# Expert weight and bias prefetch in the MoE feed-forward stage: load ordering on the sync queue and its completion semaphores

A Trainium2 kernel in raw Bass, reviewed for correctness before it was run.

## The reference

~~~python
import numpy as np
import jax
import jax.numpy as jnp
def _softmax(x, axis=-1):
    return jax.nn.softmax(x, axis=axis)
def _gelu(x):
    return jax.nn.gelu(x, approximate=True)
def _silu(x):
    return jax.nn.silu(x)
def _sigmoid(x):
    return jax.nn.sigmoid(x)
def _layernorm(x, axis=-1, eps=1e-05):
    m = jnp.mean(x, axis=axis, keepdims=True)
    v = jnp.var(x, axis=axis, keepdims=True)
    return (x - m) / jnp.sqrt(v + eps)
def _scatter_add(tgt, idx, src, axis=0):
    return tgt.at[idx].add(src)
def _segment_sum(src, seg, n):
    return jax.ops.segment_sum(src, seg, n)
kernel_name = 'mk_hybrid_d1_jaxref_r4_9f74d3'
def setup_inputs(seed: int=0):
    np.random.seed(seed)
    _w = jnp.asarray
    def _L0_attn_a_setup():
        import jax, jax.numpy as jnp
        import numpy as np
        B, T, D = (2, 512, 256)
        H = 16
        DH = D // H
        EPS = 1e-06
        def _feature_map(x):
            return jax.nn.elu(x) + 1.0
        key = jax.random.key(seed)
        ks = jax.random.split(key, 9)
        s = 0.02
        return {'x': jax.random.normal(ks[0], (B, T, D), dtype=jnp.float32), 'Wq': jax.random.normal(ks[1], (D, D), dtype=jnp.float32) * s, 'bq': jnp.zeros((D,), dtype=jnp.float32), 'Wk': jax.random.normal(ks[2], (D, D), dtype=jnp.float32) * s, 'bk': jnp.zeros((D,), dtype=jnp.float32), 'Wv': jax.random.normal(ks[3], (D, D), dtype=jnp.float32) * s, 'bv': jnp.zeros((D,), dtype=jnp.float32), 'Wo': jax.random.normal(ks[4], (D, D), dtype=jnp.float32) * s, 'bo': jnp.zeros((D,), dtype=jnp.float32)}
    _L0_attn_a_in = _L0_attn_a_setup()
    def _L0_attn_b_setup():
        import jax, jax.numpy as jnp
        import numpy as np
        HEADS = 16
        NUM_LANDMARKS = 64
        PINV_ITERS = 6
        D_MODEL = 256
        def _moore_penrose_pinv(x, num_iters):
            m = x.shape[-1]
            I = jnp.eye(m, dtype=x.dtype)
            V = x
            for _ in range(num_iters):
                KV = x @ V
                V = 0.25 * V @ (13.0 * I - KV @ (15.0 * I - KV @ (7.0 * I - KV)))
            return V
        key = jax.random.key(seed)
        k1, k2, k3 = jax.random.split(key, 3)
        b, n, d = (4, 1024, D_MODEL)
        hidden_states = jax.random.normal(k1, (b, n, d), dtype=jnp.float32)
        Wqkv = jax.random.normal(k2, (d, 3 * d), dtype=jnp.float32) * 0.02
        bqkv = jnp.zeros((3 * d,), dtype=jnp.float32)
        Wout = jax.random.normal(k3, (d, d), dtype=jnp.float32) * 0.02
        bout = jnp.zeros((d,), dtype=jnp.float32)
        return {'hidden_states': hidden_states, 'Wqkv': Wqkv, 'bqkv': bqkv, 'Wout': Wout, 'bout': bout}
    _L0_attn_b_in = _L0_attn_b_setup()
    def _L0_ffn_setup():
        import math
        import jax, jax.numpy as jnp
        import numpy as np
        NUM_EXPERTS = 16
        TOP_K = 2
        CAPACITY_FACTOR = 1.25
        key = jax.random.key(seed)
        k1, k2, k3, k4 = jax.random.split(key, 4)
        d, dff, E = (256, 1024, NUM_EXPERTS)
        x = jax.random.normal(k1, (4, 512, d), dtype=jnp.float32)
        router_w = jax.random.normal(k2, (E, d), dtype=jnp.float32) * d ** (-0.5)
        router_b = jnp.zeros((E,), dtype=jnp.float32)
        w1 = jax.random.normal(k3, (E, d, dff), dtype=jnp.float32) * 0.02
        b1 = jnp.zeros((E, dff), dtype=jnp.float32)
        w2 = jax.random.normal(k4, (E, dff, d), dtype=jnp.float32) * 0.02
        b2 = jnp.zeros((E, d), dtype=jnp.float32)
        return {'x': x, 'router_w': router_w, 'router_b': router_b, 'w1': w1, 'b1': b1, 'w2': w2, 'b2': b2}
    _L0_ffn_in = _L0_ffn_setup()
    _d = {'L0_attn_a_x': _L0_attn_a_in['x'], 'L0_attn_a_Wq': _L0_attn_a_in['Wq'], 'L0_attn_a_bq': _L0_attn_a_in['bq'], 'L0_attn_a_Wk': _L0_attn_a_in['Wk'], 'L0_attn_a_bk': _L0_attn_a_in['bk'], 'L0_attn_a_Wv': _L0_attn_a_in['Wv'], 'L0_attn_a_bv': _L0_attn_a_in['bv'], 'L0_attn_a_Wo': _L0_attn_a_in['Wo'], 'L0_attn_a_bo': _L0_attn_a_in['bo'], 'L0_attn_b_Wqkv': _L0_attn_b_in['Wqkv'], 'L0_attn_b_bqkv': _L0_attn_b_in['bqkv'], 'L0_attn_b_Wout': _L0_attn_b_in['Wout'], 'L0_attn_b_bout': _L0_attn_b_in['bout'], 'L0_ffn_router_w': _L0_ffn_in['router_w'], 'L0_ffn_router_b': _L0_ffn_in['router_b'], 'L0_ffn_w1': _L0_ffn_in['w1'], 'L0_ffn_b1': _L0_ffn_in['b1'], 'L0_ffn_w2': _L0_ffn_in['w2'], 'L0_ffn_b2': _L0_ffn_in['b2']}
    _x0 = _d['L0_attn_a_x']
    _d['L0_attn_a_x'] = jax.random.normal(jax.random.fold_in(jax.random.key(seed), 1), (4, 1024, 256), dtype=_x0.dtype)
    del _x0
    return _d
def reference(L0_attn_a_x, L0_attn_a_Wq, L0_attn_a_bq, L0_attn_a_Wk, L0_attn_a_bk, L0_attn_a_Wv, L0_attn_a_bv, L0_attn_a_Wo, L0_attn_a_bo, L0_attn_b_Wqkv, L0_attn_b_bqkv, L0_attn_b_Wout, L0_attn_b_bout, L0_ffn_router_w, L0_ffn_router_b, L0_ffn_w1, L0_ffn_b1, L0_ffn_w2, L0_ffn_b2):
    def _L0_attn_a_ref(x, Wq, bq, Wk, bk, Wv, bv, Wo, bo):
        import jax, jax.numpy as jnp
        import numpy as np
        B, T, D = (2, 512, 256)
        H = 16
        DH = D // H
        EPS = 1e-06
        def _feature_map(x):
            return jax.nn.elu(x) + 1.0
        b, t, d = x.shape
        q = (x @ Wq.T + bq).reshape(b, t, H, DH).transpose(0, 2, 1, 3)
        k = (x @ Wk.T + bk).reshape(b, t, H, DH).transpose(0, 2, 1, 3)
        v = (x @ Wv.T + bv).reshape(b, t, H, DH).transpose(0, 2, 1, 3)
        q = _feature_map(q)
        k = _feature_map(k)
        kv = jnp.einsum('bhtd,bhte->bhtde', k, v)
        kv_cum = jnp.cumsum(kv, axis=2)
        numerator = jnp.einsum('bhtd,bhtde->bhte', q, kv_cum)
        k_cum = jnp.cumsum(k, axis=2)
        denominator = jnp.einsum('bhtd,bhtd->bht', q, k_cum)
        denominator = jnp.maximum(denominator, EPS)[..., None]
        out = numerator / denominator
        out = out.transpose(0, 2, 1, 3).reshape(b, t, d)
        return out @ Wo.T + bo
    def _L0_attn_b_ref(hidden_states, Wqkv, bqkv, Wout, bout):
        import jax, jax.numpy as jnp
        import numpy as np
        HEADS = 16
        NUM_LANDMARKS = 64
        PINV_ITERS = 6
        D_MODEL = 256
        def _moore_penrose_pinv(x, num_iters):
            m = x.shape[-1]
            I = jnp.eye(m, dtype=x.dtype)
            V = x
            for _ in range(num_iters):
                KV = x @ V
                V = 0.25 * V @ (13.0 * I - KV @ (15.0 * I - KV @ (7.0 * I - KV)))
            return V
        b, n, d = hidden_states.shape
        h, m = (HEADS, NUM_LANDMARKS)
        dh = d // h
        scale = 1.0 / np.sqrt(dh).astype(np.float32)
        l = n // m
        qkv = hidden_states @ Wqkv + bqkv
        q, k, v = jnp.split(qkv, 3, axis=-1)
        def to_heads(t):
            return t.reshape(b, n, h, dh).transpose(0, 2, 1, 3)
        q, k, v = (to_heads(q), to_heads(k), to_heads(v))
        q = q * scale
        q_l = q.reshape(b, h, m, l, dh).mean(axis=3)
        k_l = k.reshape(b, h, m, l, dh).mean(axis=3)
        sim1 = jnp.einsum('bhid,bhjd->bhij', q, k_l)
        sim2 = jnp.einsum('bhid,bhjd->bhij', q_l, k_l)
        sim3 = jnp.einsum('bhid,bhjd->bhij', q_l, k)
        attn1 = jax.nn.softmax(sim1, axis=-1)
        attn2 = jax.nn.softmax(sim2, axis=-1)
        attn3 = jax.nn.softmax(sim3, axis=-1)
        attn2_inv = _moore_penrose_pinv(attn2, PINV_ITERS)
        out = attn1 @ (attn2_inv @ (attn3 @ v))
        out = out.transpose(0, 2, 1, 3).reshape(b, n, d)
        out = out @ Wout + bout
        return out
    def _L0_ffn_ref(x, router_w, router_b, w1, b1, w2, b2):
        import math
        import jax, jax.numpy as jnp
        import numpy as np
        NUM_EXPERTS = 16
        TOP_K = 2
        CAPACITY_FACTOR = 1.25
        E, k = (NUM_EXPERTS, TOP_K)
        B, S, d = x.shape
        tokens = B * S
        capacity = max(1, int(math.ceil(CAPACITY_FACTOR * tokens * k / E)))
        x2d = x.reshape(tokens, d)
        logits = x2d @ router_w.T + router_b
        vals, idx = jax.lax.top_k(logits, k)
        gates = jax.nn.softmax(vals, axis=-1)
        flat_e = idx.reshape(-1)
        oh = (flat_e[:, None] == jnp.arange(E)[None, :]).astype(jnp.int32)
        pos = jnp.take_along_axis(jnp.cumsum(oh, axis=0) - 1, flat_e[:, None], axis=1)[:, 0]
        kept = pos < capacity
        kept2 = kept.reshape(tokens, k)
        denom = jnp.sum(gates * kept2, axis=-1, keepdims=True)
        gates = jnp.where(kept2, gates / (denom + 1e-09), 0.0)
        slot = flat_e * capacity + pos
        slot_safe = jnp.where(kept, slot, E * capacity)
        x_rep = jnp.repeat(x2d, k, axis=0)
        buf = jnp.zeros((E * capacity + 1, d), x.dtype).at[slot_safe].set(x_rep)
        packed = buf[:E * capacity].reshape(E, capacity, d)
        h = jax.nn.gelu(jnp.einsum('ecd,edf->ecf', packed, w1) + b1[:, None, :], approximate=False)
        expert_out = jnp.einsum('ecf,efd->ecd', h, w2) + b2[:, None, :]
        eflat = expert_out.reshape(E * capacity, d)
        gathered = eflat[jnp.clip(slot, 0, E * capacity - 1)]
        w = (gates.reshape(-1) * kept.astype(x.dtype))[:, None]
        out = (gathered * w).reshape(tokens, k, d).sum(axis=1)
        return out.reshape(B, S, d)
    x = L0_attn_a_x
    x = x + _L0_attn_a_ref(_layernorm(x, axis=-1), L0_attn_a_Wq, L0_attn_a_bq, L0_attn_a_Wk, L0_attn_a_bk, L0_attn_a_Wv, L0_attn_a_bv, L0_attn_a_Wo, L0_attn_a_bo)
    x = x + _L0_ffn_ref(_layernorm(x, axis=-1), L0_ffn_router_w, L0_ffn_router_b, L0_ffn_w1, L0_ffn_b1, L0_ffn_w2, L0_ffn_b2)
    x = x + _L0_attn_b_ref(_layernorm(x, axis=-1), L0_attn_b_Wqkv, L0_attn_b_bqkv, L0_attn_b_Wout, L0_attn_b_bout)
    x = x + _L0_ffn_ref(_layernorm(x, axis=-1), L0_ffn_router_w, L0_ffn_router_b, L0_ffn_w1, L0_ffn_b1, L0_ffn_w2, L0_ffn_b2)
    return x
_drawn_inputs = setup_inputs
def setup_inputs(seed=0):
    import zlib
    import numpy as np
    out = dict(_drawn_inputs(seed))
    spreads = {'L0_attn_a_bq': (0.0, 0.8),
     'L0_attn_a_bk': (0.0, 0.8),
     'L0_attn_a_bv': (0.0, 0.1),
     'L0_attn_a_bo': (0.0, 0.1),
     'L0_attn_b_bqkv': (0.0, 0.1),
     'L0_attn_b_bout': (0.0, 0.1),
     'L0_ffn_router_b': (0.0, 0.1),
     'L0_ffn_b1': (0.0, 0.1),
     'L0_ffn_b2': (0.0, 0.1)}
    factors = {'L0_attn_a_Wq': 8.0, 'L0_attn_a_Wk': 8.0, 'L0_attn_a_Wv': 3.839, 'L0_attn_b_Wqkv': 3.226}
    for name, (base, spread) in spreads.items():
        noise = np.random.default_rng([zlib.crc32(name.encode()), seed]).standard_normal(out[name].shape)
        drawn = base * np.exp(spread * noise) if base else spread * noise
        out[name] = jnp.asarray(drawn.astype(out[name].dtype))
    for name, factor in factors.items():
        out[name] = (out[name] * factor).astype(out[name].dtype)
    return out
~~~

## The kernel before

This version passed the check below.

Parts that the change does not touch are left out, as marked.

~~~python
from contextlib import ExitStack
import concourse.bass as bass
import numpy as np
from concourse import mybir
F32 = mybir.dt.float32
BF16 = mybir.dt.bfloat16
F32R = mybir.dt.float32r
I32 = mybir.dt.int32
ALU = mybir.AluOpType
ACT = mybir.ActivationFunctionType
AX_X = mybir.AxisListType.X
AX_XY = mybir.AxisListType.XY
P = 128
LN_EPS = 1e-5
DEN_EPS = 1e-6
C_IDENT = 0
C_CAUSAL = 128
C_HEAD8 = 256
C_BLOCK = 264
C_KEEP = 536
C_STRICT = 568
C_IOTA = 696
C_EYE7 = 712
C_TRASH = 904
C_WIDTH = 968
# ... lines 26 to 54 left out
class Buffers:
    def __init__(self, nc, stack):
        self.nc, self.stack = nc, stack
    def sb(self, name, shape, dt=F32):
        return self.stack.enter_context(self.nc.sbuf_tensor(name, shape, dt))
    def ps(self, name, shape=(P, 512), dt=F32):
        return self.stack.enter_context(self.nc.psum_tensor(name, list(shape), dt))
    def sem(self, name):
        return self.stack.enter_context(self.nc.semaphore(name))
# ... lines 64 to 70 left out
def linear_attention(nc, core, x_in, wqkT, wvT, woT, bqk, bv, bo, rwT, rb, logits):
    x, xn_all, cst, NT = core.x, core.xn, core.cst, core.NT
    NH, DH = 16, 16
    KD = 2
    LX, LA, LB, LC, LD = 0, 1, 2, 3, 4
    with ExitStack() as stack:
        B = Buffers(nc, stack)
# ... lines 78 to 148 left out
        N_LOADS = 9
        with nc.Block() as block:
            @block.sync
            def _(sp):
# ... lines 153 to 161 left out
                sp.dma_start(bias_qk[:, :], bqk.rearrange("(g p) -> p g", p=P), allow_slow_non_contiguous=True).then_inc(loaded, 16)
                sp.dma_start(bias_v[:, :], bv[None, :].to_broadcast([P, 256])).then_inc(loaded, 16)
                sp.dma_start(bias_o[:, :], bo[None, :].to_broadcast([P, 256])).then_inc(loaded, 16)
                sp.dma_start(bias_r[:, :], rb[None, :].to_broadcast([P, 16])).then_inc(loaded, 16)
                sp.wait_ge(zero_made, 1)
                slots = core.NE * core.CAP
                sp.dma_start(core.slots_dram[0:slots, :].rearrange("(p a b) d -> p a (b d)", p=P, b=10),
                             zero[:, :].unsqueeze(1).to_broadcast([P, slots // P // 10, 2560])).then_inc(core.zeroed, 16)
            @block.gpsimd
            def _(pool):
# ... lines 172 to 177 left out
                def step(it, par, live):
# ... lines 179 to 187 left out
                    if live(LA):
# ... lines 189 to 192 left out
                        for half in range(2):
                            ins = pool.tensor_tensor(
                                qbd[:, q, half, :, :],
                                phi[:, q, half:half + 1, :].to_broadcast([P, 8, P]),
                                cst[:, C_HEAD8:C_HEAD8 + 8].unsqueeze(2).to_broadcast([P, 8, P]), ALU.mult)
                        ins.then_inc(qbd_ready, 1)
                    if live(LC):
# ... lines 200 to 331 left out
            def _(dve):
# ... lines 333 to 343 left out
                def step(it, par, live):
                    if live(LX):
                        variance(x[:, it, :], stats[:, par, :], mv[:, par, :], ln_chain, 3 * it)
                    if live(LB):
                        i = it - LB
                        for g in range(4):
                            at_least(dve, s_psum, 4 * i + g + 1)
                            at_least(dve, o_psum, i)
                            dve.tensor_tensor(sc[:, 4 * g:4 * g + 4, :],
                                              b_s[g % 2][:, :].rearrange("p (h t) -> p h t", h=4),
                                              cst[:, C_CAUSAL:C_CAUSAL + P].unsqueeze(1).to_broadcast([P, 4, P]),
                                              ALU.mult).then_inc(s_ready, 1)
                    if live(LA):
# ... lines 357 to 379 left out
                    if live(LB):
# ... lines 381 to 388 left out
                        dve.tensor_tensor(o[:, q, :].rearrange("p (h e) -> p h e", h=NH), ops[:, :, 0:DH],
                                          rec[:, :].unsqueeze(2).to_broadcast([P, NH, DH]), ALU.mult).then_inc(o_ready, 1)
                    if live(LC):
                        i, q = it - LC, (par + LC) % 2
# ... lines 393 to 401 left out
                    if live(LB):
                        i, q = it - LB, (par + LB) % 2
                        keep = cst[:, bass.ds(i + C_KEEP, 1)]
                        at_least(dve, st_psum, i + 1)
                        dve.scalar_tensor_tensor(stmp[:, :], b_st[:, 0:272], keep, cst[:, C_BLOCK:C_BLOCK + 272],
# ... lines 407 to 412 left out
def route_and_dispatch(nc, core, logits, name, call):
    NT, NE, CAP = core.NT, core.NE, core.CAP
    SLOTS = NE * CAP
    cst, xn = core.cst, core.xn
    with ExitStack() as stack:
        B = Buffers(nc, stack)
# ... lines 419 to 435 left out
        counts = core.bank[0]
        chain = core.shared.sem("r_chain")
        gap_ready = core.shared.sem("r_gap_ready")
        exp_ready = core.shared.sem("r_exp_ready")
        hot_ready = core.shared.sem("r_hot_ready")
        counts_psum = core.shared.sem("r_counts_psum")
        slots_ready = core.shared.sem("r_slots_ready")
        scattered = core.shared.sem("r_scattered")
        with nc.Block() as block:
            @block.vector
            def _(dve):
                CHAIN = 30
                n = [CHAIN * call]
                def link(ins):
                    n[0] += 1
                    ins.then_inc(chain, 1)
                    dve.wait_ge(chain, n[0])
                iota = cst[:, C_IOTA:C_IOTA + NE].unsqueeze(1).to_broadcast(wide)
                dve.tensor_copy(strict[:, :], cst[:, C_STRICT:C_STRICT + P])
                dve.memset(ones[:, :], 1.0)
                dve.memset(hot_pad[:, 0:NE], 0.0)
                scores = logits[:, :, :]
                for r in range(2):
                    link(dve.tensor_reduce(top[:, r, :], scores, AX_X, ALU.max))
                    link(dve.tensor_tensor(eq[:, :, :], scores, top[:, r, :].unsqueeze(2).to_broadcast(wide), ALU.is_equal))
                    link(dve.scalar_tensor_tensor(key[:, :, :], eq[:, :, :], -float(NE), iota, ALU.mult, ALU.add))
                    link(dve.tensor_reduce(which[:, r, :], key[:, :, :], AX_X, ALU.min))
                    link(dve.tensor_tensor(hot[:, r, :, :], key[:, :, :], which[:, r, :].unsqueeze(2).to_broadcast(wide), ALU.is_equal))
                    if r == 0:
                        link(dve.scalar_tensor_tensor(rest[:, :, :], hot[:, 0, :, :], -3.0e38, scores, ALU.mult, ALU.add))
                        scores = rest[:, :, :]
                link(dve.tensor_tensor(hot_sum.rearrange("p (t e) -> p t e", e=NE), hot[:, 0, :, :], hot[:, 1, :, :], ALU.add))
                dve.tensor_tensor(tmp[:, 0, :], top[:, 1, :], top[:, 0, :], ALU.subtract).then_inc(gap_ready, 1)
                dve.wait_ge(exp_ready, call + 1)
                link(dve.tensor_scalar(total[:, :], tmp[:, 1, :], 1.0, None, ALU.add))
                link(dve.reciprocal(gate[:, 0, :], total[:, :]))
                link(dve.tensor_tensor(gate[:, 1, :], gate[:, 0, :], tmp[:, 1, :], ALU.mult))
                dve.wait_ge(counts_psum, call + 1)
                for r in range(2):
                    link(dve.tensor_tensor(key[:, :, :], hot[:, r, :, :], counts[:, 0:NT * NE].rearrange("p (t e) -> p t e", e=NE), ALU.mult))
                    link(dve.tensor_reduce(pos[:, r, :], key[:, :, :], AX_X, ALU.add))
                link(dve.tensor_scalar(kept[:, :, :], pos[:, :, :], float(CAP), None, ALU.is_lt))
                link(dve.scalar_tensor_tensor(pos[:, :, :], which[:, :, :], float(CAP), pos[:, :, :], ALU.mult, ALU.add))
                trash = cst[:, C_TRASH:C_TRASH + 2 * NT].rearrange("p (r t) -> p r t", r=2)
                link(dve.tensor_tensor(tmp[:, :, :], pos[:, :, :], trash, ALU.subtract))
                link(dve.tensor_tensor(tmp[:, :, :], tmp[:, :, :], kept[:, :, :], ALU.mult))
                link(dve.tensor_tensor(tmp[:, :, :], tmp[:, :, :], trash, ALU.add))
                dve.tensor_scalar(scatter_at[:, :].rearrange("p (r t) -> p r t", r=2), tmp[:, :, :], float(SLOTS), None,
                                  ALU.add).then_inc(slots_ready, 1)
                link(dve.scalar_tensor_tensor(core.gather_at[:, :].rearrange("p (r t) -> p r t", r=2), pos[:, :, :],
                                              float(SLOTS), kept[:, :, :], ALU.add, ALU.mult))
                link(dve.tensor_tensor(gate[:, :, :], gate[:, :, :], kept[:, :, :], ALU.mult))
                link(dve.tensor_tensor(total[:, :], gate[:, 0, :], gate[:, 1, :], ALU.add))
                link(dve.tensor_scalar(total[:, :], total[:, :], 1e-9, None, ALU.add))
                link(dve.reciprocal(total[:, :], total[:, :]))
                link(dve.tensor_tensor(core.weight[:, :, :], gate[:, :, :], total[:, :].unsqueeze(1).to_broadcast([P, 2, NT]), ALU.mult))
                assert n[0] == CHAIN * (call + 1)
            @block.scalar
            def _(act):
                act.wait_ge(gap_ready, call + 1)
                act.activation(tmp[:, 1, :], tmp[:, 0, :], ACT.Exp).then_inc(exp_ready, 1)
            @block.tensor
            def _(pe):
                pe.wait_ge(gap_ready, call + 1)
                pe.matmul(counts[:, 0:NT * NE], strict[:, :], hot_sum, start=True, stop=False)
                for back in range(2, NT):
                    pe.matmul(counts[:, NE * back:NE * NT], ones[:, :], hot_pad[:, NE:NE + NE * (NT - back)],
                              start=False, stop=False, skip_group_check=True)
                pe.matmul(counts[:, 0:NE * NT], ones[:, :], hot_pad[:, 0:NE * NT], start=False, stop=True).then_inc(counts_psum, 1)
            @block.gpsimd
            def _(pool):
                pool.wait_ge(core.zeroed, 16)
                pool.wait_ge(slots_ready, call + 1)
                for j in range(2 * NT):
                    pool.indirect_dma_start(
                        out=core.slots_dram[:, :], out_offset=bass.IndirectOffsetOnAxis(ap=scatter_at[:, j:j + 1], axis=0),
                        in_=xn[:, j % NT, :], in_offset=None).then_inc(scattered, 16)
                pool.wait_ge(scattered, 16 * 2 * NT * (call + 1))
def experts(nc, core, w1, b1, w2, b2, name, call):
    NE, CAP = core.NE, core.CAP
    D, F = w1.shape[1], w1.shape[2]
    KD, KF, TS = D // P, F // P, CAP // P
    HALF = CAP // 2
    LT, LM = 0, 1
    BEFORE = NE * call
    with ExitStack() as stack:
        B = Buffers(nc, stack)
        w1b = B.sb(name + "e_w1", [P, KD, F])
        w1_high = B.sb(name + "e_w1_high", [P, KD, F], F32R)
        w1_low = B.sb(name + "e_w1_low", [P, KD, F], F32R)
        w2b = B.sb(name + "e_w2", [P, KF, D])
        w2_high = B.sb(name + "e_w2_high", [P, KF, D], F32R)
        w2_low = B.sb(name + "e_w2_low", [P, KF, D], F32R)
        b1b = B.sb(name + "e_b1", [P, 2, KF])
        b2b = B.sb(name + "e_b2", [P, 2, D])
        tok = B.sb(name + "e_tok", [P, 2, TS, D])
        tokT_high = B.sb(name + "e_tokT_high", [P, 2, KD, CAP], F32R)
        tokT_low = B.sb(name + "e_tokT_low", [P, 2, KD, CAP], F32R)
        RING = 4
        h = B.sb(name + "e_h", [P, RING, CAP])
        hT_high = B.sb(name + "e_hT_high", [P, KF, CAP], F32R)
        hT_low = B.sb(name + "e_hT_low", [P, KF, CAP], F32R)
        y = B.sb(name + "e_y", [P, 2, TS, D])
        psum, bank = core.psum, core.bank
        w1_loaded = core.shared.sem("e_w1_loaded")
        w2_loaded = core.shared.sem("e_w2_loaded")
        tok_loaded = [core.shared.sem(f"e_tok_loaded{u}") for u in range(2)]
        w1_halved = core.shared.sem("e_w1_halved")
        w1_split = core.shared.sem("e_w1_split")
        w2_halved = core.shared.sem("e_w2_halved")
        w2_split = core.shared.sem("e_w2_split")
        tokT_psum = core.shared.sem("e_tokT_psum")
        tokT_chain = core.shared.sem("e_tokT_chain")
        tokT_ready = core.shared.sem("e_tokT_ready")
        h_psum = core.shared.sem("e_h_psum")
        h_made = core.shared.sem("e_h_made")
        h_high = core.shared.sem("e_h_high")
        h_split = core.shared.sem("e_h_split")
        y_psum = core.shared.sem("e_y_psum")
        y_ready = core.shared.sem("e_y_ready")
        y_stored = [core.shared.sem(f"e_y_stored{u}") for u in range(2)]
        ident = core.cst[:, C_IDENT:C_IDENT + P]
        T_AFTER = [1, 3, 5]
        T_GROUPS = [(6, [(0, 0, 4)]), (7, [(1, 0, 4)]), (6, [(0, 4, TS - 4), (1, 4, TS - 4)])]
        def turns(eng, depth, step):
            first = 2
            for it in range(first):
                step(it, it % 2, it // 2, lambda lag, it=it: 0 <= it - lag < NE)
            with eng.Fori(first // 2, NE // 2) as turn:
                for u in range(2):
                    step(2 * turn + u, u, turn, lambda lag: True)
            for it in range(NE, NE + depth):
                step(it, it % 2, it // 2, lambda lag, it=it: 0 <= it - lag < NE)
        with nc.Block() as block:
            @block.sync
            def _(sp):
                def step(it, u, turn, live):
                    if live(0):
                        e, g = it, it + BEFORE
                        at_least(sp, tokT_psum, 3 * (g - 1))
                        sp.dma_start(tok[:, u, :, :], core.slots_dram[bass.ds(e * CAP, CAP), :].rearrange("(p t) d -> p t d", t=TS)).then_inc(tok_loaded[u], 16)
                        at_least(sp, h_made, KF * (g - 1))
                        at_least(sp, w1_split, g)
                        sp.dma_start(w1b[:, :, :], w1[bass.ds(e, 1), :, :].rearrange("o (k p) f -> p (o k) f", p=P)).then_inc(w1_loaded, 16)
                        sp.dma_start(b1b[:, u, :], b1[bass.ds(e, 1), :, :].rearrange("o p c -> (o p) c")).then_inc(w1_loaded, 16)
                        at_least(sp, y_ready, TS * (g - 1))
                        at_least(sp, w2_split, g)
                        sp.dma_start(w2b[:, :, :], w2[bass.ds(e, 1), :, :].rearrange("o (c p) d -> p (o c) d", p=P)).then_inc(w2_loaded, 16)
                        sp.dma_start(b2b[:, u, :], b2[bass.ds(e, 1), :].to_broadcast([P, D])).then_inc(w2_loaded, 16)
                    if live(2):
                        e, g = it - 2, it - 2 + BEFORE
                        at_least(sp, y_ready, TS * (g + 1))
                        sp.dma_start(core.expert_out[bass.ds(e * CAP, CAP), :].rearrange("(p t) d -> p t d", t=TS), y[:, u, :, :]).then_inc(y_stored[u], 16)
                turns(sp, 2, step)
                for u in range(2):
                    sp.wait_ge(y_stored[u], 16 * (NE // 2) * (call + 1))
            @block.gpsimd
            def _(pool):
                def step(it, u, turn, live):
                    e, g = it, it + BEFORE
                    pool.wait_ge(w1_halved, g + 1)
                    pool.tensor_tensor(w1_low[:, :, :], w1b[:, :, :], w1_high[:, :, :].bitcast(F32), ALU.subtract).then_inc(w1_split, 1)
                    pool.wait_ge(w2_halved, g + 1)
                    pool.tensor_tensor(w2_low[:, :, :], w2b[:, :, :], w2_high[:, :, :].bitcast(F32), ALU.subtract).then_inc(w2_split, 1)
                turns(pool, 0, step)
            @block.tensor
            def _(pe):
                def transposes(g, u, turn, n):
                    b, runs = T_GROUPS[n]
                    if n == 0:
                        pe.wait_ge(tok_loaded[u], 16 * ((turn + BEFORE // 2) + 1))
                    at_least(pe, tokT_ready, 3 * g + n - 1 if n != 1 else 3 * g - 1)
                    at = 0
                    for k, t0, m in runs:
                        for t in range(t0, t0 + m):
                            ins = pe.transpose(bank[b][:, at:at + P], tok[:, u, t, P * k:P * k + P], ident)
                            at += P
                    ins.then_inc(tokT_psum, 1)
                def step(it, u, turn, live):
                    if not live(LM):
                        for n in range(3):
                            transposes(it + BEFORE, u, turn, n)
                        return
                    e, g, v = it - LM, it - LM + BEFORE, 1 - u
                    pe.wait_ge(w1_split, g + 1)
                    pe.wait_ge(tokT_ready, 3 * (g + 1))
                    for c in range(KF):
                        at_least(pe, h_made, KF * g + c - 1)
                        f = slice(P * c, P * c + P)
                        for half in range(2):
                            s = slice(HALF * half, HALF * half + HALF)
                            for k in range(KD):
                                out = bank[2 * (c % 2) + half][:, 0:HALF]
                                high, low = w1_high[:, k, f], w1_low[:, k, f]
                                pe.matmul(out, high, tokT_high[:, v, k, s], start=(k == 0), stop=False)
                                pe.matmul(out, high, tokT_low[:, v, k, s], start=False, stop=False)
                                ins = pe.matmul(out, low, tokT_high[:, v, k, s], start=False, stop=(k == KD - 1))
                        ins.then_inc(h_psum, 1)
                        if live(LT) and c in T_AFTER:
                            transposes(it + BEFORE, u, turn, T_AFTER.index(c))
                    pe.wait_ge(w2_split, g + 1)
                    def product(t, chunks):
                        s = slice(P * t, P * t + P)
                        for c in chunks:
                            if t == 0 or c == KF - 1:
                                pe.wait_ge(h_split, KF * g + c + 1)
                            out = bank[4 + t % 2][:, 0:D]
                            high, low = hT_high[:, c, s], hT_low[:, c, s]
                            pe.matmul(out, high, w2_high[:, c, :], start=(c == 0), stop=False)
                            pe.matmul(out, high, w2_low[:, c, :], start=False, stop=False)
                            ins = pe.matmul(out, low, w2_high[:, c, :], start=False, stop=(c == KF - 1))
                        return ins
                    at_least(pe, y_ready, TS * g)
                    for t in range(2):
                        product(t, range(KF - 1))
                    for t in range(2):
                        product(t, [KF - 1]).then_inc(y_psum, 1)
                    for t in range(2, TS):
                        at_least(pe, y_ready, TS * g + t - 1)
                        product(t, range(KF)).then_inc(y_psum, 1)
                turns(pe, 1, step)
            @block.scalar
            def _(act):
                def step(it, u, turn, live):
                    if live(LM):
                        e, g, v = it - LM, it - LM + BEFORE, 1 - u
                        act.wait_ge(w2_loaded, 32 * (g + 1))
                        at_least(act, y_psum, TS * g)
                        act.activation(w2_high[:, :, :], w2b[:, :, :], ACT.Copy).then_inc(w2_halved, 1)
                        for c in range(KF + 1):
                            if c < KF:
                                act.wait_ge(h_psum, KF * g + c + 1)
                                at_least(act, h_split, KF * g + c - RING + 1)
                                act.activation(h[:, c % RING, :].rearrange("p (a b) -> p a b", a=2), psum[:, 2 * (c % 2):2 * (c % 2) + 2, 0:HALF],
                                               ACT.Gelu, bias=b1b[:, v, c:c + 1]).then_inc(h_made, 1)
                            if c >= 1:
                                act.wait_ge(h_made, KF * g + c)
                                act.activation(hT_high[:, c - 1, :], h[:, (c - 1) % RING, :], ACT.Copy).then_inc(h_high, 1)
                    if live(0):
                        e, g = it, it + BEFORE
                        act.wait_ge(w1_loaded, 32 * (g + 1))
                        at_least(act, h_psum, KF * g)
                        act.activation(w1_high[:, :, :], w1b[:, :, :], ACT.Copy).then_inc(w1_halved, 1)
                turns(act, 1, step)
            @block.vector
            def _(dve):
                def transposed(g, u, n):
                    b, runs = T_GROUPS[n]
                    dve.wait_ge(tokT_psum, 3 * g + n + 1)
                    k0, t0, m = runs[0]
                    if len(runs) == 1:
                        at, src = (slice(None), u, k0, slice(P * t0, P * (t0 + m))), bank[b][:, 0:P * m]
                    else:
                        at = (slice(None), u, slice(None), slice(P * t0, P * (t0 + m)))
                        src = bank[b][:, 0:KD * P * m].rearrange("p (k s) -> p k s", k=KD)
                    dve.tensor_copy(tokT_high[at], src).then_inc(tokT_chain, 1)
                    dve.wait_ge(tokT_chain, 3 * g + n + 1)
                    dve.tensor_tensor(tokT_low[at], src, tokT_high[at].bitcast(F32), ALU.subtract).then_inc(tokT_ready, 1)
                def step(it, u, turn, live):
                    if not live(LM):
                        for n in range(3):
                            transposed(it + BEFORE, u, n)
                    else:
                        e, g = it - LM, it - LM + BEFORE
                        for c in range(KF):
                            dve.wait_ge(h_high, KF * g + c + 1)
                            dve.tensor_tensor(hT_low[:, c, :], h[:, c % RING, :], hT_high[:, c, :].bitcast(F32), ALU.subtract).then_inc(h_split, 1)
                            if live(LT) and c in T_AFTER:
                                transposed(it + BEFORE, u, T_AFTER.index(c))
                    if live(LM):
                        e, g, v = it - LM, it - LM + BEFORE, 1 - u
                        before = turn - 1 if u == 0 else turn
                        at_least(dve, y_stored[v], 16 * (before + BEFORE // 2))
                        for t in range(TS):
                            dve.wait_ge(y_psum, TS * g + t + 1)
                            dve.tensor_tensor(y[:, v, t, :], bank[4 + t % 2][:, 0:D], b2b[:, v, :], ALU.add).then_inc(y_ready, 1)
                turns(dve, 1, step)
def combine(nc, core, out, name, call):
    NT, x = core.NT, core.x
    R = 4
    with ExitStack() as stack:
        B = Buffers(nc, stack)
        rows = B.sb(name + "c_rows", [P, R, 2, 256])
        fetched = [core.shared.sem(f"c_fetched{u}") for u in range(R)]
        added = core.shared.sem("c_added")
        stored = core.shared.sem("c_stored")
        with nc.Block() as block:
            @block.gpsimd
            def _(pool):
                for i in range(NT):
                    if i >= R:
                        pool.wait_ge(added, 2 * (i - R + 1) + 2 * NT * call)
                    for r in range(2):
                        pool.indirect_dma_start(
                            out=rows[:, i % R, r, :], out_offset=None, in_=core.expert_out[:, :],
                            in_offset=bass.IndirectOffsetOnAxis(ap=core.gather_at[:, r * NT + i:r * NT + i + 1], axis=0),
                        ).then_inc(fetched[i % R], 16)
            @block.vector
            def _(dve):
                with dve.Fori(0, NT // R) as turn:
                    for u in range(R):
                        i = R * turn + u
                        dve.wait_ge(fetched[u], 32 * (turn + 1 + NT // R * call))
                        for r in range(2):
                            if r == 1:
                                dve.wait_ge(added, 2 * i + 1 + 2 * NT * call)
                            dve.scalar_tensor_tensor(x[:, i, :], rows[:, u, r, :], core.weight[:, r, bass.ds(i, 1)], x[:, i, :],
                                                     ALU.mult, ALU.add).then_inc(added, 1)
            if out is not None:
                @block.sync
                def _(sp):
                    with sp.Fori(0, NT // R) as turn:
                        sp.wait_ge(added, 2 * R * (turn + 1) + 2 * NT * call)
                        sp.dma_start(out[bass.ds(turn * R * P, R * P), :].rearrange("(t p) d -> p t d", p=P),
                                     x[:, bass.ds(turn * R, R), :]).then_inc(stored, 16)
                    sp.wait_ge(stored, 16 * (NT // R))
def nystrom_attention(nc, core, wqkT, wvT, woT, bqk, bv, bo, rwT, rb, logits):
    x, xn_all, cst, NT = core.x, core.xn, core.cst, core.NT
    KD, BT = 2, 8
    NB = NT // BT
    PR = 8
    ITERS = 6
    SIM1, SIM2, SIM3 = 1.0 / 64, 1.0 / 1024, 1.0 / 64
    with ExitStack() as stack:
        B = Buffers(nc, stack)
        wqk = B.sb("n_wqk", [P, KD, 512])
        wv = B.sb("n_wv", [P, KD, 256])
        wo = B.sb("n_wo", [P, KD, 256])
        rw = B.sb("n_rw", [P, KD, 16])
        bias_qk = B.sb("n_bias_qk", [P, 4])
        bias_v = B.sb("n_bias_v", [P, 256])
        bias_o = B.sb("n_bias_o", [P, 256])
        bias_r = B.sb("n_bias_r", [P, 16])
        tick = B.sb("n_tick", [P, 2])
        stats = B.sb("n_stats", [P, 6])
        mv = B.sb("n_mv", [P, 2])
        rstd = B.sb("n_rstd", [P, 1])
        xln = B.sb("n_xln", [P, 2, 256])
        xlnT = B.sb("n_xlnT", [P, 2, KD, P])
        q_next = B.sb("n_q_next", [P, KD, BT * P])
        qT = B.sb("n_qT", [P, KD, BT * P])
        kT = B.sb("n_kT", [P, KD, BT * P])
        v = B.sb("n_v", [P, BT, 256])
        q_sum = B.sb("n_q_sum", [P, KD, 64])
        k_sum = B.sb("n_k_sum", [P, KD, 64])
        q_blk = B.sb("n_q_blk", [P, KD, 8, 64])
        k_blk = B.sb("n_k_blk", [P, KD, 8, 64])
        e3 = B.sb("n_e3", [P, 2, BT * P])
        e3T = B.sb("n_e3T", [P, 2, BT, P])
        max3 = B.sb("n_max3", [P, PR])
        neg3 = B.sb("n_neg3", [P, PR])
        sum3 = B.sb("n_sum3", [P, PR])
        rec3 = B.sb("n_rec3", [P, PR])
# ... lines 789 to 817 left out
        S = {name: B.sem("n_" + name) for name in names}
        ident = cst[:, C_IDENT:C_IDENT + P]
        eye = [cst[:, C_EYE7 + 64 * n:C_EYE7 + 64 * n + 64].unsqueeze(1).to_broadcast([P, 4, 64]) for n in range(3)]
        TOP, LOW = slice(0, 64), slice(64, P)
        X_PER, Y_PER = 1 + 3 * ITERS - 1, 1 + ITERS
# ... lines 823 to 854 left out
        with nc.Block() as block:
            @block.sync
            def _(sp):
                for dst, src in ((wqk, wqkT), (wv, wvT), (wo, woT), (rw, rwT)):
                    sp.dma_start(dst[:, :, :], src.rearrange("(k p) n -> p k n", p=P)).then_inc(S["loaded"], 16)
                sp.dma_start(bias_qk[:, :], bqk.rearrange("(g p) -> p g", p=P), allow_slow_non_contiguous=True).then_inc(S["loaded"], 16)
                sp.dma_start(bias_v[:, :], bv[None, :].to_broadcast([P, 256])).then_inc(S["loaded"], 16)
                sp.dma_start(bias_o[:, :], bo[None, :].to_broadcast([P, 256])).then_inc(S["loaded"], 16)
                sp.dma_start(bias_r[:, :], rb[None, :].to_broadcast([P, 16])).then_inc(S["loaded"], 16)
            @block.gpsimd
            def _(pool):
# ... lines 866 to 875 left out
                def pairs(b):
# ... lines 877 to 879 left out
                    for k in range(KD):
                        ins = pool.tensor_tensor(k_blk[:, k, :, :], k_sum[:, k:k + 1, :].to_broadcast([P, 8, 64]),
                                                 cst[:, C_HEAD8:C_HEAD8 + 8].unsqueeze(2).to_broadcast([P, 8, 64]), ALU.mult)
                    ins.then_inc(S["k_blk_ready"], 1)
                    pool.tensor_copy(qT[:, :, :], q_next[:, :, :]).then_inc(S["q_moved"], 1)
# ... lines 885 to 1116 left out
            def _(dve):
# ... lines 1118 to 1145 left out
                def pairs(b):
                    dve.wait_ge(S["sums_ready"], 2 * BT * b + 2 * BT)
                    at_least(dve, S["s3_psum"], PR * b)
                    for k in range(KD):
                        ins = dve.tensor_tensor(q_blk[:, k, :, :], q_sum[:, k:k + 1, :].to_broadcast([P, 8, 64]),
                                                cst[:, C_HEAD8:C_HEAD8 + 8].unsqueeze(2).to_broadcast([P, 8, 64]), ALU.mult)
                    ins.then_inc(S["q_blk_ready"], 1)
                    s2_ps = bank[7][:, :].rearrange("p (a c) -> p a c", a=PR)
                    dve.wait_ge(S["s2_psum"], b + 1)
                    dve.tensor_reduce(max2[:, :], s2_ps, AX_X, ALU.max).then_inc(S["s2_chain"], 1)
                    dve.wait_ge(S["s2_chain"], 3 * b + 1)
                    dve.tensor_tensor(s2[:, :, :], s2_ps, max2[:, :].unsqueeze(2).to_broadcast([P, PR, 64]), ALU.subtract).then_inc(S["s2_shifted"], 1)
                    for step in range(PR + 1):
                        if step < PR:
# ... lines 1160 to 1170 left out
                        if step == 2:
# ... lines 1172 to 1175 left out
                            dve.wait_ge(S["s2_chain"], 3 * b + 3)
                            rec2 = max2[:, :].unsqueeze(2).to_broadcast([P, PR, 64])
                            dve.tensor_tensor(pw[:, :, 0:64], s2[:, :, :], rec2, ALU.mult)
                            dve.tensor_tensor(p_blk[TOP, :, 0:64], s2[TOP, :, :], rec2[TOP], ALU.mult)
# ... lines 1180 to 1184 left out
                    b3 = bank[6][:, 0:256].rearrange("p (a c) -> p a c", a=PR)
                    r3 = rec3[:, :].unsqueeze(2).to_broadcast([P, PR, 16])
                    dve.tensor_tensor(pw[TOP, :, 64:80], b3[TOP, :, 0:16], r3[TOP], ALU.mult)
                    dve.tensor_tensor(pw[LOW, :, 64:80], b3[LOW, :, 16:32], r3[LOW], ALU.mult).then_inc(S["w_ready"], 1)
# ... lines 1189 to 1210 left out
                def rows(b):
                    for step in range(BT + 3):
                        if step < BT:
                            for half in range(2):
# ... lines 1215 to 1219 left out
                                at_least(dve, S["e1_ready"], 2 * BT * b + max(2 * step + half - 1, 0))
                                dve.tensor_tensor(s1[:, half, :, :], s_ps, max1[:, half, :].unsqueeze(2).to_broadcast([P, 8, 64]),
                                                  ALU.subtract).then_inc(S["s1_shifted"], 1)
                        if 0 <= step - 1 < BT:
# ... lines 1224 to 1235 left out
                        if 0 <= step - 1 < BT:
# ... lines 1237 to 1242 left out
                            dve.tensor_tensor(o[:, u, :].rearrange("p (h e) -> p h e", h=16), ops[:, :, 0:16],
                                              den[:, :].unsqueeze(2).to_broadcast([P, 16, 16]), ALU.mult).then_inc(S["o_ready"], 1)
                        if 0 <= step - 2 < BT:
                            i, u = BT * b + step - 2, step % 2
# ... lines 1247 to 1257 left out
def build_program(nc, a, out):
    with ExitStack() as stack:
        B = Buffers(nc, stack)
# ... lines 1261 to 1272 left out
        core.slots_dram = nc.dram_tensor("slots_dram", [slots + spare, 256], F32, kind="Internal").ap()
        core.expert_out = nc.dram_tensor("expert_out", [slots, 256], F32, kind="Internal").ap()
        core.zeroed = B.sem("zeroed")
        core.shared = Shared(B)
        with ExitStack() as tokens:
            core.xn = Buffers(nc, tokens).sb("xn_tokens_a", [P, core.NT, 256])
            linear_attention(nc, core, a["x"], a["a_wqkT"], a["a_wvT"], a["a_woT"], a["a_bqk"], a["a_bv"], a["a_bo"],
                             a["rwT"], a["rb"], logits)
            route_and_dispatch(nc, core, logits, "f_", 0)
        experts(nc, core, a["w1"], a["b1"], a["w2"], a["b2"], "f_", 0)
        combine(nc, core, None, "f_", 0)
        with ExitStack() as tokens:
# ... lines 1285 to 1287 left out
            route_and_dispatch(nc, core, logits, "g_", 1)
        experts(nc, core, a["w1"], a["b1"], a["w2"], a["b2"], "g_", 1)
        combine(nc, core, out, "g_", 1)
def kernel(**inputs):
# ... lines 1292 to 1295 left out
    arrays = {
# ... lines 1297 to 1308 left out
        "w2": z["ffn_w2"],
        "b2": z["ffn_b2"],
        "n_wqk": wqkv[:, :512],
        "n_wv": wqkv[:, 512:],
# ... lines 1313 to 1319 left out
    aps = {k: nc.dram_tensor("in_" + k, v.shape, mybir.dt.from_np(v.dtype), kind="ExternalInput").ap() for k, v in arrays.items()}
    out = nc.dram_tensor("out", [4096, 256], F32, kind="ExternalOutput").ap()
# ... lines 1322 to 1325 left out
~~~

## The change

The change lets the sync queue prefetch the next expert's weights with fewer waits. The first-layer loads no longer wait on `h_made`, because `w1_split` already stands behind the Gelus that last read the bias slot. The second-layer bias gets its own pair of semaphores, `b2_loaded[u]`, one per buffer half, and is issued ahead of the `w2_split` wait. ScalarE then waits only for the `w2b` weights, while VectorE waits for the bias where it adds it.

~~~diff
--- before.py
+++ after.py
@@ -538,8 +538,9 @@
         y = B.sb(name + "e_y", [P, 2, TS, D])
         psum, bank = core.psum, core.bank
         w1_loaded = core.shared.sem("e_w1_loaded")
         w2_loaded = core.shared.sem("e_w2_loaded")
+        b2_loaded = [core.shared.sem(f"e_b2_loaded{u}") for u in range(2)]
         tok_loaded = [core.shared.sem(f"e_tok_loaded{u}") for u in range(2)]
         w1_halved = core.shared.sem("e_w1_halved")
         w1_split = core.shared.sem("e_w1_split")
         w2_halved = core.shared.sem("e_w2_halved")
@@ -573,16 +574,15 @@
                     if live(0):
                         e, g = it, it + BEFORE
                         at_least(sp, tokT_psum, 3 * (g - 1))
                         sp.dma_start(tok[:, u, :, :], core.slots_dram[bass.ds(e * CAP, CAP), :].rearrange("(p t) d -> p t d", t=TS)).then_inc(tok_loaded[u], 16)
-                        at_least(sp, h_made, KF * (g - 1))
                         at_least(sp, w1_split, g)
                         sp.dma_start(w1b[:, :, :], w1[bass.ds(e, 1), :, :].rearrange("o (k p) f -> p (o k) f", p=P)).then_inc(w1_loaded, 16)
                         sp.dma_start(b1b[:, u, :], b1[bass.ds(e, 1), :, :].rearrange("o p c -> (o p) c")).then_inc(w1_loaded, 16)
                         at_least(sp, y_ready, TS * (g - 1))
+                        sp.dma_start(b2b[:, u, :], b2[bass.ds(e, 1), :].to_broadcast([P, D])).then_inc(b2_loaded[u], 16)
                         at_least(sp, w2_split, g)
                         sp.dma_start(w2b[:, :, :], w2[bass.ds(e, 1), :, :].rearrange("o (c p) d -> p (o c) d", p=P)).then_inc(w2_loaded, 16)
-                        sp.dma_start(b2b[:, u, :], b2[bass.ds(e, 1), :].to_broadcast([P, D])).then_inc(w2_loaded, 16)
                     if live(2):
                         e, g = it - 2, it - 2 + BEFORE
                         at_least(sp, y_ready, TS * (g + 1))
                         sp.dma_start(core.expert_out[bass.ds(e * CAP, CAP), :].rearrange("(p t) d -> p t d", t=TS), y[:, u, :, :]).then_inc(y_stored[u], 16)
@@ -658,9 +658,9 @@
             def _(act):
                 def step(it, u, turn, live):
                     if live(LM):
                         e, g, v = it - LM, it - LM + BEFORE, 1 - u
-                        act.wait_ge(w2_loaded, 32 * (g + 1))
+                        act.wait_ge(w2_loaded, 16 * (g + 1))
                         at_least(act, y_psum, TS * g)
                         act.activation(w2_high[:, :, :], w2b[:, :, :], ACT.Copy).then_inc(w2_halved, 1)
                         for c in range(KF + 1):
                             if c < KF:
@@ -705,8 +705,9 @@
                     if live(LM):
                         e, g, v = it - LM, it - LM + BEFORE, 1 - u
                         before = turn - 1 if u == 0 else turn
                         at_least(dve, y_stored[v], 16 * (before + BEFORE // 2))
+                        dve.wait_ge(b2_loaded[v], 16 * (before + 1 + BEFORE // 2))
                         for t in range(TS):
                             dve.wait_ge(y_psum, TS * g + t + 1)
                             dve.tensor_tensor(y[:, v, t, :], bank[4 + t % 2][:, 0:D], b2b[:, v, :], ALU.add).then_inc(y_ready, 1)
                 turns(dve, 1, step)
~~~

## The check

The check is the build for the chip, then a run in the instruction-level simulator with its race detector on. The run must end, and the outputs must be finite and agree with the reference within bounds. The ways it can end:

A. it passes
B. a data race: two accesses to the same memory (SBUF, PSUM or DRAM) that nothing orders, a PSUM bank conflict among them
C. a semaphore race: a wait that different increments can meet, or an increment or clear that is not ordered with a wait and can change what the wait sees
D. deadlock or hang: instructions wait on each other for ever, whether the build finds the cycle, the simulator stops, or the run times out
E. NaN or inf turns up in an output or on the way
F. wrong values: finite, but they differ from the reference by more than the check allows
G. a read of memory that was never written or still holds another tile's data, or an access out of bounds
H. the build refuses the kernel: no space, an operand or instruction that the hardware rules do not allow, or a check of the builder such as low-precision accumulation
I. the chip stops the program with an error

## The review, before the run

Sizes used below: NE = 16, CAP = 640, TS = 5, KF = 8. `BEFORE` is 0 in the first call and 16 in the second.

**`b1b` after the `h_made` wait is gone (least trusted place).** The load for expert e overwrites `b1b[:, u, :]`, last read by the Gelus of expert e-2. The remaining guard is `at_least(sp, w1_split, g)`.
- `w1_split` = g means Pool finished `w1_low` for expert g-1, which required `pool.wait_ge(w1_halved, g)`.
- ScalarE makes that increment in the `live(0)` half of step e-1. In program order this follows the whole `live(LM)` half, which runs the Gelus of expert e-2.
- In that loop c = KF executes `act.wait_ge(h_made, KF * g + c)`, so ScalarE has seen all eight Gelus of e-2 complete before it issues the `w1_high` copy.
- The chain is Gelu, `h_made`, `w1_halved`, `w1_split`, DMA. It is closed, and it implies the removed threshold KF*(g-1).

The old code already relied on the same transitive path: ScalarE's read of `w1b` reaches the sync queue only through Pool's `w1_split`.

**`w1b` and `w1_loaded`.** Both readers of `w1b` are behind `w1_split`. Each expert still adds 32. Expert g+1's loads cannot start until ScalarE has passed the wait for 32*(g+1), so no later increment can meet an earlier wait.

**`b2b` write after read.** Slot u was last read by the `y` adds of expert g-2. `at_least(sp, y_ready, TS * (g - 1))` covers experts through g-2 and still precedes the moved DMA.

**`b2b` read after write.** VectorE now waits `16 * (before + 1 + BEFORE // 2)` on `b2_loaded[v]`.
- it = 1: e = 0, v = 0, before = 0, wait 16; one load has been made on that half.
- it = 2: u = 0, turn = 1, e = 1, v = 1, before = 0, wait 16; correct.
- it = 3: e = 2, v = 0, before = 1, wait 32; loads 0 and 2.
- it = 16: u = 0, turn = 8, e = 15, v = 1, before = 7, wait 128; eight loads.
- Second call: BEFORE // 2 adds 8 loads, which is 128 per half. The first call leaves exactly 128 on each.

The next load on a half is behind `y_ready` of the expert whose adds follow this wait, so one half never has two loads in flight. As the Trainium skill's "DMA: Bandwidth & Descriptors" warns, two in-flight DMAs sharing a semaphore can satisfy a wait early; the split into two semaphores avoids that.

**`w2_loaded`.** One DMA per expert adds 16, and the sole waiter was changed to `16 * (g + 1)`. Expert g+1's `w2b` load is behind `w2_split` >= g+1, which follows both reads of `w2b` and ScalarE's wait. The bias was formerly covered by that ScalarE wait; no other reader of `b2b` exists.

**Deadlock.** The bias load of expert e needs `w1_split` = e, `y_ready` = 5(e-1) and the earlier token-load guard. All of these come from work on experts e-1 or older. VectorE waits for that bias only in its step e+1. The load moved earlier past `w2_split`, and one wait was removed, so no cycle appears.

**Loop values.** `before` is already used in a register expression in the adjacent `y_stored` wait. Adding a constant is the same form, and `combine` passes such expressions straight to `wait_ge`.

**Resources.** Two semaphores are added through `core.shared`, with the same names in both calls. The visible expert, routing and combine semaphores total a few dozen against the 256 on the core, of which some are reserved. No SBUF or PSUM allocation changes.

**Shapes and numerics.** The `b2b` DMA is unchanged apart from its place and semaphore. No arithmetic, bank or accumulation flag changes.

Remaining doubt is in unseen helpers (`at_least`, `Shared`) and how the detector follows a three-engine chain.

Chances: A 93%, B 3%, C 1.5%, D 1%, E 0.2%, F 0.5%, G 0.3%, H 0.4%, I 0.1%.

Forecast: A

## The result

The version passed the check.

## An earlier try

An earlier version of this change failed with a semaphore race:

~~~text
SemaphoreRace: SP (I-1643) increments semaphore 145:e_w2_loaded from 32 to 48 and is not ordered after Activation (I-2891)'s wait for it >= 32, which can be met by SP (I-1637) (incremented it to 16), SP (I-1638) (incremented it to 32) and also by SP (I-1638) (incremented it to 32) and this update: on hardware the wait may pass after either.
~~~

From that version to this one:

~~~diff
--- before.py
+++ after.py
@@ -533,18 +533,19 @@
         tokT_low = B.sb(name + "e_tokT_low", [P, 2, KD, CAP], F32R)
         RING = 4
         h = B.sb(name + "e_h", [P, RING, CAP])
         hT_high = B.sb(name + "e_hT_high", [P, KF, CAP], F32R)
         hT_low = B.sb(name + "e_hT_low", [P, KF, CAP], F32R)
         y = B.sb(name + "e_y", [P, 2, TS, D])
         psum, bank = core.psum, core.bank
         w1_loaded = core.shared.sem("e_w1_loaded")
         w2_loaded = core.shared.sem("e_w2_loaded")
+        b2_loaded = [core.shared.sem(f"e_b2_loaded{u}") for u in range(2)]
         tok_loaded = [core.shared.sem(f"e_tok_loaded{u}") for u in range(2)]
         w1_halved = core.shared.sem("e_w1_halved")
         w1_split = core.shared.sem("e_w1_split")
         w2_halved = core.shared.sem("e_w2_halved")
         w2_split = core.shared.sem("e_w2_split")
         tokT_psum = core.shared.sem("e_tokT_psum")
         tokT_chain = core.shared.sem("e_tokT_chain")
         tokT_ready = core.shared.sem("e_tokT_ready")
         h_psum = core.shared.sem("e_h_psum")
@@ -572,19 +573,19 @@
                 def step(it, u, turn, live):
                     if live(0):
                         e, g = it, it + BEFORE
                         at_least(sp, tokT_psum, 3 * (g - 1))
                         sp.dma_start(tok[:, u, :, :], core.slots_dram[bass.ds(e * CAP, CAP), :].rearrange("(p t) d -> p t d", t=TS)).then_inc(tok_loaded[u], 16)
                         at_least(sp, w1_split, g)
                         sp.dma_start(w1b[:, :, :], w1[bass.ds(e, 1), :, :].rearrange("o (k p) f -> p (o k) f", p=P)).then_inc(w1_loaded, 16)
                         sp.dma_start(b1b[:, u, :], b1[bass.ds(e, 1), :, :].rearrange("o p c -> (o p) c")).then_inc(w1_loaded, 16)
                         at_least(sp, y_ready, TS * (g - 1))
-                        sp.dma_start(b2b[:, u, :], b2[bass.ds(e, 1), :].to_broadcast([P, D])).then_inc(w2_loaded, 16)
+                        sp.dma_start(b2b[:, u, :], b2[bass.ds(e, 1), :].to_broadcast([P, D])).then_inc(b2_loaded[u], 16)
                         at_least(sp, w2_split, g)
                         sp.dma_start(w2b[:, :, :], w2[bass.ds(e, 1), :, :].rearrange("o (c p) d -> p (o c) d", p=P)).then_inc(w2_loaded, 16)
                     if live(2):
                         e, g = it - 2, it - 2 + BEFORE
                         at_least(sp, y_ready, TS * (g + 1))
                         sp.dma_start(core.expert_out[bass.ds(e * CAP, CAP), :].rearrange("(p t) d -> p t d", t=TS), y[:, u, :, :]).then_inc(y_stored[u], 16)
                 turns(sp, 2, step)
                 for u in range(2):
                     sp.wait_ge(y_stored[u], 16 * (NE // 2) * (call + 1))
@@ -652,19 +653,19 @@
                     for t in range(2, TS):
                         at_least(pe, y_ready, TS * g + t - 1)
                         product(t, range(KF)).then_inc(y_psum, 1)
                 turns(pe, 1, step)
             @block.scalar
             def _(act):
                 def step(it, u, turn, live):
                     if live(LM):
                         e, g, v = it - LM, it - LM + BEFORE, 1 - u
-                        act.wait_ge(w2_loaded, 32 * (g + 1))
+                        act.wait_ge(w2_loaded, 16 * (g + 1))
                         at_least(act, y_psum, TS * g)
                         act.activation(w2_high[:, :, :], w2b[:, :, :], ACT.Copy).then_inc(w2_halved, 1)
                         for c in range(KF + 1):
                             if c < KF:
                                 act.wait_ge(h_psum, KF * g + c + 1)
                                 at_least(act, h_split, KF * g + c - RING + 1)
                                 act.activation(h[:, c % RING, :].rearrange("p (a b) -> p a b", a=2), psum[:, 2 * (c % 2):2 * (c % 2) + 2, 0:HALF],
                                                ACT.Gelu, bias=b1b[:, v, c:c + 1]).then_inc(h_made, 1)
                             if c >= 1:
@@ -699,18 +700,19 @@
                         for c in range(KF):
                             dve.wait_ge(h_high, KF * g + c + 1)
                             dve.tensor_tensor(hT_low[:, c, :], h[:, c % RING, :], hT_high[:, c, :].bitcast(F32), ALU.subtract).then_inc(h_split, 1)
                             if live(LT) and c in T_AFTER:
                                 transposed(it + BEFORE, u, T_AFTER.index(c))
                     if live(LM):
                         e, g, v = it - LM, it - LM + BEFORE, 1 - u
                         before = turn - 1 if u == 0 else turn
                         at_least(dve, y_stored[v], 16 * (before + BEFORE // 2))
+                        dve.wait_ge(b2_loaded[v], 16 * (before + 1 + BEFORE // 2))
                         for t in range(TS):
                             dve.wait_ge(y_psum, TS * g + t + 1)
                             dve.tensor_tensor(y[:, v, t, :], bank[4 + t % 2][:, 0:D], b2b[:, v, :], ALU.add).then_inc(y_ready, 1)
                 turns(dve, 1, step)
 def combine(nc, core, out, name, call):
     NT, x = core.NT, core.x
     R = 4
     with ExitStack() as stack:
         B = Buffers(nc, stack)
~~~

## Which parts matter

Each of these was run through the same check:

- the change without its part at lines 582 to 584 (from `at_least(sp, w2_split, g)`) of the kernel before: failed with a semaphore race ("SemaphoreRace: Activation (I-2891) waits for semaphore $145 e_w2_loaded >= 16, which can be met by SP (I-1637) (incremented it to 16) and also by SP (I-1638) (incremented it to 32): on hardware the wait may pass after either.")
- the change without its part at lines 662 to 662 (from `act.wait_ge(w2_loaded, 32 * (g + 1))`) of the kernel before: deadlocked ("DeadlockException: Deadlock detected! / simulate(): machine quiescent with 64 timeline(s) still parked — deadlock: /   core 0 I-11255: parked on DeviceAcquire { device: Engine { engine: Activation, component: WAIT_STAGE }, role: OTHER, parts: DeviceParts { mask: 65535, mode: 0 } }")

## Why

**The counts on `w2_loaded`.** In this version the only DMA that raises it is the `w2b` load, by 16 per expert, and ScalarE waits `act.wait_ge(w2_loaded, 16 * (g + 1))`. The next `w2b` load stands behind `at_least(sp, w2_split, g)`. Pool raises `w2_split` only after `w2_halved`, and ScalarE raises `w2_halved` after that very wait. So no later increment can help to meet an earlier wait.

The earlier try shows what this separation buys. There the bias load had already moved above the `w2_split` wait but still raised `w2_loaded`. The first two increments, to 16 and 32, are expert 0's `b2b` and `w2b`. The third, `increments semaphore 145:e_w2_loaded from 32 to 48`, is therefore expert 1's bias.

That load needed `w1_split` to reach 1, which follows ScalarE's step 0. ScalarE's first wait on `w2_loaded` comes only in step 1, so nothing ordered the two. The detector said that the wait for 32 could be met with this update in place of an intended one. By the same arithmetic, the two biases alone reach 32 without the weights; the message does not list that pair.

**Increment and threshold must change together.** Two runs with a part left out show this.
- With the load order and increments of lines 582 to 584 unchanged, both loads raise `w2_loaded` while ScalarE waits for 16. Either load can meet that wait, and the detector reported exactly this pair.
- With the old threshold `32 * (g + 1)`, the run deadlocked. In code order, ScalarE's wait for expert 0 stands before the `w2_high` copy that raises `w2_halved`. Only `w2b` of expert 0 has raised the semaphore, to 16. The next 16 comes from expert 1's `w2b`, behind `w2_split` at 1, which needs that copy. ScalarE thus waits for SP, SP for Pool, and Pool for ScalarE.

**The bias itself.** ScalarE's wait used to cover `b2b` on its way to VectorE. Now VectorE waits itself: `dve.wait_ge(b2_loaded[v], 16 * (before + 1 + BEFORE // 2))`. At step 1 this is 16; at step 16 of the first call it is 128, after eight loads on the half. The next load on the same half waits for `y_ready` at the end of the adds that follow this wait, so a half has one load in flight. That guard, `at_least(sp, y_ready, TS * (g - 1))`, also keeps the new bias from overwriting one still being read.

A single semaphore for both halves would lose this: of VectorE's adds, expert e+1's load waits for none later than those of expert e-1, so it could be in flight during expert e's wait (not run). Leaving out VectorE's wait would leave the bias with no wait of its own (not run).

**The dropped `h_made` wait.** The load into `b1b[:, u, :]` for expert e overwrites what the Gelus of e-2 read. In ScalarE's step e-1, the pass with c = KF runs `act.wait_ge(h_made, KF * g + c)`, with g counting expert e-2. This equals the removed threshold for e. Only afterwards does the step raise `w1_halved`, Pool then raises `w1_split`, and SP waits for it. This cover rests on the `w1_high` copy standing after the Gelu loop in `step`.

**What is not settled.** No run varied the `h_made` wait or VectorE's wait alone. Those two places rest on reading the code and on the pass of the whole version.

## On a chip

The pass does not show whether loading the bias earlier saves any time on a chip; nothing shown bears on that.

## The review in hindsight

The forecast was right. The deciding step for the semaphores is "One DMA per expert adds 16, and the sole waiter was changed to `16 * (g + 1)`", followed by the chain through `w2_split`. The runs confirm both halves of it: the old increments gave a semaphore race, the old threshold a deadlock.

The `b1b` trace was also sound. It found the `h_made` wait at c = KF, which gives the same threshold as the removed line.

One thing was left unsaid. The warning about two in-flight DMAs on one semaphore was applied only to the two halves of `b2_loaded`. The review did not ask what would happen if the moved bias load had stayed on `w2_loaded`, which is where the earlier try failed. This did not affect the verdict, because the `w2_loaded` paragraph closes that path for the version under review.

## What to carry to other kernels

When a DMA moves above a wait, look at its completion semaphore as well as its buffer: the wait it jumped may have been what kept its increment from meeting another engine's earlier wait. If that order is gone, give the load its own semaphore, one per buffer half where two loads can be in flight, and check that a half's next load cannot start before the wait for its previous one has passed. Then change the increment count and every threshold on the old semaphore together, and place a new wait at the engine that reads the data. Before removing a wait as redundant, follow the remaining chain to a completed read, not merely an issued one.
